# A change to a kernel

A Trainium2 kernel in raw Bass. Each change is traced through the code before it is run; then its result is given, and at the end why.

## The inputs

From the reference program:

~~~python
kernel_name = 'mk_early_fusion_embed_d1_tok_img256_r4_35f27a'
~~~

The reference program's inputs, by name, type and shape:

~~~text
x: float32 [8, 64, 64, 3]
x_txt: int32 [8, 512]
fside_BS_continuous_positions: float32 [8, 512]
L0_tok_fc0_w: float32 [3, 64]
L0_tok_fc0_b: float32 [64]
L0_tok_w1r: float32 [4, 64, 64, 16, 16]
L0_tok_w1i: float32 [4, 64, 64, 16, 16]
L0_tok_w2r: float32 [4, 64, 64, 16, 16]
L0_tok_w2i: float32 [4, 64, 64, 16, 16]
L0_tok_pw_w: float32 [4, 64, 64]
L0_tok_pw_b: float32 [4, 64]
L0_tok_gamma: float32 [4, 64]
L0_tok_beta: float32 [4, 64]
L0_tok_fc1_w: float32 [64, 128]
L0_tok_fc1_b: float32 [128]
L0_tok_fc2_w: float32 [128, 1]
L0_tok_fc2_b: float32 [1]
L0_txt_emb: float32 [64, 64]
L0_txt_locality_shapes: float32 [64, 4]
L0_txt_w1: float32 [128, 64, 7]
L0_txt_b1: float32 [128]
L0_txt_w2: float32 [64, 128, 5]
L0_txt_b2: float32 [64]
L0_txt_w3: float32 [1, 64, 3]
L0_txt_b3: float32 [1]
L0_txt_multiscale_widths: float32 [4]
L0_txt_scale_weights: float32 [4]
L0_attn_A_diag: float32 [64]
L0_attn_G_diag: float32 [64]
L0_attn_dt: float32 [64]
L0_attn_Bmat: float32 [64, 64, 2]
L0_attn_Cmat: float32 [64, 64, 2]
L0_attn_D: float32 [64]
L0_ffn_router_w1: float32 [64, 32]
L0_ffn_router_b1: float32 [32]
L0_ffn_router_w2: float32 [32, 6]
L0_ffn_router_b2: float32 [6]
L0_ffn_expert_w1: float32 [6, 64, 64]
L0_ffn_expert_b1: float32 [6, 64]
L0_ffn_expert_w2: float32 [6, 64, 64]
L0_ffn_expert_b2: float32 [6, 64]
L0_ffn_expert_w3: float32 [6, 64, 64]
L0_ffn_expert_b3: float32 [6, 64]
~~~

## The kernel

This version passes the check below. Parts that the changes do not touch are left out, as marked.

~~~python
from contextlib import ExitStack
import concourse.bass as bass
from concourse import mybir
import numpy as np
F32 = mybir.dt.float32
I32 = mybir.dt.int32
ALU = mybir.AluOpType
ACT = mybir.ActivationFunctionType
AX_X = mybir.AxisListType.X
P = 128
B, BP = 8, 4
X = Y = 64
C = D = 64
LAYERS = 4
KX, KY = 32, 16
PX = X * Y
NPAIR = X // 2
S = 512
ST = S // P
SCALES = 4
L = X + S
TILES = B * L // P
TT = B * ST
T = 16
CH = S // T
E, EP = 6, 3
EPS = 1e-5
TWO_PI_IN = 2 * np.pi * (1 - 2.0 ** -21)
NS = 8
NW = 8
WC = KX * C // 2
TILES_OF_CONSTANTS = {
# ... lines 33 to 39 left out
AT, WIDTH = {}, {}
# ... lines 41 to 46 left out
UNITS = 16
AT_STEP = {}
# ... lines 49 to 53 left out
    for _u in range(6):
        AT_STEP["out", 5 * _u + _k] = (10 + _u, _part)
AT_STEP["out", 31] = (UNITS, "p")
STEPS = KY + 2
FORWARD_X = [(2, 3), (4, 5), (6, 7), (8, 9), (10, 11), (12,), (13,), (14,), (15,)] + [()] * (STEPS - 9)
INVERSE_X = [()] * 9 + [(0, 1), (2, 3), (4, 5), (6, 7), (8, 9), (10, 11), (12, 13), (), (14, 15)]
READ_Z = [(), (0,), (1,), (2,), (3,)] + [()] * 5 + [(4, 5), (6, 7), (8, 9), (10, 11), (12, 13), (14,), (15,), ()]
ODD_POWERS = [(3, 1), (5, 3), (9, 4), (13, 3)]
POWER_ROUNDS = 8 + len(ODD_POWERS)
SCAN_AT = 23
GA = 8
def build_program(nc, xs, toks, pos, cmain, ctext, ctail, lconst, wspec, out):
    nc.disable_value_cache = True
    with ExitStack() as ctx:
        def sb(name, shape, dt=F32):
            return ctx.enter_context(nc.sbuf_tensor(name, shape, dt))
        def sem(name):
            return ctx.enter_context(nc.semaphore(name))
        hbuf = sb("hbuf", [P, BP, PX])
        abuf = sb("abuf", [P, 16, B * C])
        big = sb("big", [P, NW * WC + NS * 512])
        stage = sb("stage", [P, 6 * 512])
        tok = sb("tok", [P, TILES, D])
        amps = sb("amps", [P, TT, D])
        tv = sb("tv", [P, 12, TT])
# ... lines 79 to 90 left out
        banks = [ctx.enter_context(nc.psum_tensor(f"bank{i}", [P, 512], F32)) for i in range(8)]
        zdram = nc.dram_tensor("zdram", (KY, 8, 4, 16, 64), F32).ap()
        wring = big[:, 0:NW * WC].rearrange("p (n w) -> p n w", w=WC)
        spec = big[:, NW * WC:NW * WC + NS * 512].rearrange("p (s k b) -> p s k b", s=NS, b=B)
        af = [stage[:, 512 * i:512 * (i + 1)] for i in range(4)]
        zs = [stage[:, 512 * i:512 * (i + 1)] for i in range(2)]
        z2 = [stage[64 * (i % 2):64 * (i % 2) + 64, 512 * (2 + i // 2):512 * (3 + i // 2)] for i in range(4)]
        NY = 2
        ys = [stage[:, 512 * (4 + i):512 * (5 + i)] for i in range(NY)]
        OB = (4, 5, 6, 0, 1, 2)
        NO = len(OB)
        ab1 = abuf[:, :, :].rearrange("p a n -> p (a n)")
        hb1 = hbuf[:, :, :].rearrange("p a n -> p (a n)")
        sp1 = big[:, :]
        csts = {"main": cst, "text": ab1[:, 4608:4608 + WIDTH["text"]], "tail": ab1[:, 5632:5632 + WIDTH["tail"]]}
        def c(name, rows=slice(0, P), lo=0, n=None):
            tile, a, b = AT[name]
            return csts[tile][rows, a + lo:(b if n is None else a + lo + n)]
        xt = [big[:, NW * WC + 512 * i:NW * WC + 512 * (i + 1)] for i in range(4)]
        XB = (0, 1, 4, 5)
        const_in = sem("const_in")
        toks_in = sem("toks_in"); onehot = sem("onehot"); pad0 = sem("pad0")
        conv1_mm = sem("conv1_mm"); conv1_act = sem("conv1_act"); conv2_mm = sem("conv2_mm")
        conv2_act = sem("conv2_act"); ctx_mm = sem("ctx_mm"); emb_mm = sem("emb_mm"); emb_out = sem("emb_out")
        tvec = sem("tvec"); tact = sem("tact")
        tail_in = sem("tail_in"); text_in = sem("text_in")
        pos_in = sem("pos_in"); xd_ready = sem("xd_ready"); r_done = sem("r_done"); squared = sem("squared")
        exp_done = sem("exp_done"); sin_done = sem("sin_done"); product = sem("product"); e_free = sem("e_free")
        summed = sem("summed"); field_mm = sem("field_mm"); field_sb = sem("field_sb"); field_tr = sem("field_tr")
        field_out = sem("field_out"); vch = sem("vch"); dstep = sem("dstep"); pstep = sem("pstep")
        x_in = sem("x_in"); fc0_mm = sem("fc0_mm"); h_ready = sem("h_ready"); lc_in = sem("lc_in")
        w_in = [sem(f"w_in{i}") for i in range(NW)]
        t_mm = sem("t_mm"); xt_dve = sem("xt_dve"); xt_act = sem("xt_act"); f1_mm = sem("f1_mm"); af_dve = sem("af_dve"); af_act = sem("af_act")
        a_in = [sem(f"a_in{i}") for i in range(4)]
        f2_mm = sem("f2_mm"); s_act = sem("s_act"); s_dve = sem("s_dve"); mix_mm = sem("mix_mm")
        zs_ready = sem("zs_ready"); z_out = [sem(f"z_out{i}") for i in range(4)]
        z_in = [sem(f"z_in{i}") for i in range(4)]
        i1_mm = sem("i1_mm"); inverse_in = sem("inverse_in"); ys_ready = sem("ys_ready"); y_in = [sem(f"y_in{i}") for i in range(NY)]
        o_mm = sem("o_mm"); o_stats = sem("o_stats"); o_act = sem("o_act"); bn_dve = sem("bn_dve")
        bn_mm = sem("bn_mm"); bn_act = sem("bn_act")
        fc1_mm = sem("fc1_mm"); fc1_act = sem("fc1_act"); fc2_mm = sem("fc2_mm"); fc0_act = sem("fc0_act"); bn_rs = sem("bn_rs"); ft_ready = sem("ft_ready")
        img_in = sem("img_in")
        ln_dve = sem("ln_dve"); ln_act = sem("ln_act"); tp_mm = sem("tp_mm"); tp_out = sem("tp_out")
# ... lines 134 to 143 left out
        stored = sem("stored")
# ... lines 145 to 148 left out
        embt = sp1[:, 8192:8192 + TT * 68].rearrange("p (t e) -> p t e", e=68)
        xin = [sp1[0:6, PX * i:PX * (i + 1)] for i in range(2)]
        eb3, rb3 = (x[:, :, :].rearrange("p a n -> p (a n)").rearrange("p (t d) -> p t d", d=D) for x in (eb, rb))
        NH = 8
# ... lines 153 to 162 left out
        ph = ab1[:, 4608:4608 + 4 * P].rearrange("p (k n) -> p k n", n=P)
# ... lines 164 to 167 left out
        def power(e):
            return pm[:, 2 ** e - 1, :] if e <= 4 else ph[:, e - 5, :]
# ... lines 170 to 182 left out
        NM = EP * TILES // 4
# ... lines 184 to 187 left out
        w1t = tok
        def bc(v, n):
            return v.unsqueeze(2).to_broadcast([P, v.shape[1], n])
        def spectrum_parts(ky):
            src = banks[4 + ky % 2][:, :].rearrange("p (b k) -> p b k", b=BP)
            for part in range(2):
                for b2 in range(2):
                    yield (spec[64 * part:64 * part + 64, ky % NS, :, b2::2].rearrange("p k b -> p b k"),
                           src[64 * b2:64 * b2 + 64, :, 64 * part:64 * part + 64])
        def spectrum_room(eng, l, ky):
            eng.wait_ge(f2_mm, 16 * l + ky + 1)
            if ky >= NS:
                eng.wait_ge(mix_mm, 32 * l + NW + 2 * (ky - NS + 1))
        def rows_done(eng, l, g):
            eng.wait_ge(xt_dve, (GA + 16) * l + (2 * g + 2 if g < GA else GA + g + 1))
            if g >= GA:
                eng.wait_ge(xt_act, (16 - GA) * l + g - GA + 1)
        def y_done(eng, l, g):
            if g < GA:
                eng.wait_ge(af_dve, GA * l + g + 1)
            else:
                eng.wait_ge(af_act, (16 - GA) * l + g - GA + 1)
        def spectrum_done(eng, l, n):
            eng.wait_ge(s_dve, 8 * l + (n + 1) // 2)
            if n > 1:
                eng.wait_ge(s_act, 8 * l + n // 2)
        block = ctx.enter_context(nc.Block())
        @block.sync
        def _(sp):
            sp.dma_start(csts["text"], ctext).then_inc(text_in, 16)
            for b in range(B):
                if b >= 2:
                    sp.wait_ge(onehot, b - 1)
                sp.dma_start(toki[:, 512 * (b % 2):512 * (b % 2 + 1)], toks[b:b + 1, :].to_broadcast([P, S])
                             ).then_inc(toks_in, 16)
                sp.wait_ge(toks_in, 16 * (b + 1))
                if b in (0, 1, 3, 5):
                    bp = (b + 1) // 2
                    if bp >= 2:
                        sp.wait_ge(fc0_mm, 8 * (bp - 1))
                    sp.dma_start(xin[bp % 2], xs[bp]).then_inc(x_in, 16)
                    sp.wait_ge(x_in, 16 * (bp + 1))
            sp.dma_start(cst[:, :], cmain).then_inc(const_in, 16)
            with sp.Fori(0, LAYERS) as l:
                def weights(n):
                    used = sp.snap(32 * l + n + 1)
                    if n == 0:
                        moved = sp.snap(l + 1)
                        sp.wait_ge(inverse_in, moved)
                    sp.wait_ge(mix_mm, used)
                    sp.wait_ge(const_in, 16)
                    sp.dma_start(wring[:, n % NW, :], wspec[bass.ds(2 * KY * l + n, 1)].rearrange("l p n -> (l p) n")
                                 ).then_inc(w_in[n % NW], 16)
                def positions(i):
                    sp.dma_start(posb[:, :], pos[bass.ds(2 * l + i, 1), :].to_broadcast([P, S])).then_inc(pos_in, 16)
                for n in range(NW):
                    weights(n)
                started = sp.snap(16 * l + 1)
                halfway = sp.snap(8 * l + ST)
                sp.wait_ge(h_ready, started)
                sp.wait_ge(const_in, 16)
                positions(0)
                for g in range(16):
                    y_done(sp, l, g)
                    sp.dma_start(abuf[g::16, :, :].rearrange("p a n -> p (a n)"), af[g % 4]).then_inc(a_in[g % 4], 16)
                def z_read(ky):
                    stored, used = sp.snap(64 * (4 * l + ky // 4 + 1)), sp.snap(16 * l + ky - 3)
                    sp.wait_ge(z_out[ky % 4], stored)
                    if ky >= 4:
                        sp.wait_ge(i1_mm, used)
                    sp.dma_start(z2[ky % 4], zdram[ky].rearrange("k q (r b) o -> (k q r) (b o)", r=2)
                                 ).then_inc(z_in[ky % 4], 16)
                for step in range(STEPS):
                    if step < KY:
                        filled = sp.snap(16 * l + step + 1)
                        sp.wait_ge(zs_ready, filled)
                        for q in range(4):
                            sp.dma_start(zdram[step, :, q].rearrange("k m o -> m k o"),
# ... lines 266 to 271 left out
                    if step == 8:
                        sp.wait_ge(xd_ready, halfway)
                        sp.wait_ge(const_in, 16)
                        positions(1)
            sp.wait_ge(o_mm, 32 * LAYERS)
# ... lines 277 to 281 left out
            for b in range(B):
                sp.wait_ge(res, b + 1)
                sp.dma_start(out[b, X:L, :].rearrange("(t p) d -> p t d", p=P),
                             w1t[:, ST * b:ST * (b + 1), :]).then_inc(stored, 16)
            sp.wait_ge(res, B + 1)
            for b in range(B):
                sp.dma_start(out[b, 0:X, :], w1t[64 * (b % 2):64 * (b % 2) + 64, TT + b // 2, :]).then_inc(stored, 16)
            sp.wait_ge(stored, 32 * B)
        @block.gpsimd
        def _(pool):
            for i in range(2):
                nc.gpsimd.memset(oh[i], 0.0)
                nc.gpsimd.memset(g1[i], 0.0)
                nc.gpsimd.memset(g2[i], 0.0).then_inc(pad0, 1)
            nc.gpsimd.memset(ampr[:, 0, :], 0.0).then_inc(e_free, 1)
            nc.gpsimd.memset(ampr[:, 1, :], 0.0).then_inc(summed, 1)
            nc.gpsimd.memset(basis[:, :], 0.0).then_inc(field_mm, 1)
            nc.gpsimd.memset(fieldt[:, :], 0.0).then_inc(inverse_in, 1)
            pool.wait_ge(tvec, 1)
            G = nc.gpsimd.tensor_tensor
            with pool.Fori(0, LAYERS) as l:
                def unit_sum(m):
                    e, t = eb[:, m % 2, :], m // 2
                    pool.wait_ge(product, 16 * l + m + 1)
                    if m % 2 == 0:
                        pool.wait_ge(field_mm, 8 * l + t + 1)
                        G(basis[:, :], e[:, 0:S], e[:, S:2 * S], ALU.add).then_inc(e_free, 1)
                        nc.gpsimd.tensor_copy(ampr[:, t % 2, :], amps[:, bass.ds(8 * l + t, 1), :].rearrange("p a d -> p (a d)")
                                              ).then_inc(pstep, 1)
                    else:
                        G(e[:, 0:S], e[:, 0:S], e[:, S:2 * S], ALU.add).then_inc(pstep, 1)
                        pool.wait_ge(pstep, 16 * l + 2 * t + 2)
                        G(basis[:, :], basis[:, :], e[:, 0:S], ALU.add).then_inc(summed, 1)
                for m in range(UNITS):
                    if m == 4:
                        pool.wait_ge(h_ready, 16 * l + 16)
                        pool.dma_start(lcst[:, :], lconst[bass.ds(l, 1)].rearrange("l p n -> (l p) n")).then_inc(lc_in, 16)
                    unit_sum(m)
            for k, (w, u, t, n) in enumerate(((w1_t, un_t, tok[:, 0:TT, :], TT), (w1_i, un_i, tok[:, TT:TILES, :], TILES - TT))):
                pool.wait_ge(ln_dve, 2 * (k + 1))
                G(w, u, c("dvec").unsqueeze(1).to_broadcast([P, n, D]), ALU.mult).then_inc(pch, 1)
                pool.wait_ge(pch, k + 1)
                G(w, w, t, ALU.add).then_inc(skip, 1)
            for n in range(9):
                pool.wait_ge(gated, 4 * (n + 1))
                G(prod[n % 2][:, :, 1:4, :], prod[n % 2][:, :, 1:4, :], prod[n % 2][:, :, 4:7, :], ALU.add).then_inc(halved, 1)
        @block.vector
        def _(dve):
            links = [0]
            def link(ins):
                links[0] += 1
                ins.then_inc(vch, 1)
                dve.wait_ge(vch, links[0])
            V = nc.vector
            dve.wait_ge(text_in, 16)
            dve.wait_ge(pad0, 2)
            for b in range(B):
                i = b % 2
                dve.wait_ge(toks_in, 16 * (b + 1))
                if b >= 2:
                    dve.wait_ge(conv1_mm, b - 1)
                    dve.wait_ge(emb_mm, b - 1)
                t = toki[:, 512 * i:512 * (i + 1)]
                V.tensor_scalar(oh[i][0:64, 3:3 + S], t[0:64, :], c("vocab", slice(0, 64)), None, ALU.is_equal)
                V.tensor_scalar(oh[i][64:128, 2:2 + S], t[64:128, :], c("vocab", slice(64, 128)), None,
                                ALU.is_equal).then_inc(onehot, 1)
                if b >= 1:
                    dve.wait_ge(emb_mm, b)
                    V.tensor_copy(embt[:, ST * (b - 1):ST * b, :],
                                  banks[6][:, 0:ST * 68].rearrange("p (t e) -> p t e", e=68)).then_inc(emb_out, 1)
            dve.wait_ge(emb_mm, B)
            V.tensor_copy(embt[:, ST * (B - 1):ST * B, :],
                          banks[6][:, 0:ST * 68].rearrange("p (t e) -> p t e", e=68)).then_inc(emb_out, 1)
            dve.wait_ge(emb_out, B)
            lp = [embt[:, :, 64 + k] for k in range(4)]
            cen, ph, absw, amp, cxs = tv[:, 0], tv[:, 1], tv[:, 2], tv[:, 3], tv[:, 4]
            rw = [tv[:, 5 + s] for s in range(SCALES)]
            sw2 = tv[:, 10, 0:SCALES]
            link(V.tensor_scalar(tv[:, 9], lp[0], 0.05, None, ALU.mult))
            link(V.tensor_tensor(cen.rearrange("p (b t) -> p b t", t=ST), tv[:, 9].rearrange("p (b t) -> p b t", t=ST),
                                 c("bytepos").unsqueeze(1).to_broadcast([P, B, ST]), ALU.add))
            link(V.tensor_scalar(ph, lp[3], 0.5, 0.25, ALU.mult, ALU.add))
            link(V.tensor_scalar(tv[:, 9], lp[1], -1.0, None, ALU.mult))
            link(V.tensor_tensor(absw, lp[1], tv[:, 9], ALU.max))
            for s in range(SCALES):
                link(V.tensor_scalar(rw[s], absw, c("widths", lo=s, n=1), EPS, ALU.mult, ALU.add))
                link(V.reciprocal(rw[s], rw[s]))
            link(V.tensor_tensor(sw2, c("swts"), c("swts"), ALU.mult))
            dve.wait_ge(tact, 2)
            link(V.tensor_tensor(amp, cxs, tv[:, 11], ALU.mult))
            link(V.tensor_tensor(amps[:, :, :], embt[:, :, 0:D], bc(amp, D), ALU.mult))
            V.tensor_copy(tv[:, 9], amp).then_inc(tvec, 1)
            agd = c("agd")
            o = lambda i: co[:, i:i + 1]
            dve.wait_ge(tact, 3)
            dts = o(0)
            link(V.tensor_tensor(o(1), dts, agd[:, 0:1], ALU.mult))
            link(V.tensor_tensor(o(2), agd[:, 1:2], o(1), ALU.subtract))
            link(V.tensor_scalar(o(2), o(2), 0.0, None, ALU.max))
            link(V.tensor_tensor(o(3), o(1), o(2), ALU.add))
            link(V.tensor_tensor(o(4), o(3), o(3), ALU.mult))
# ... lines 383 to 390 left out
            link(V.memset(co[:, 10:14], 1.0))
            lo, hi = slice(0, 64), slice(64, 128)
            for col, top, bot in ((10, 8, 9), (11, 0, None), (12, 8, 0), (13, 9, None)):
                link(V.tensor_copy(co[lo, col:col + 1], co[lo, top:top + 1]))
                if bot is not None:
                    link(V.tensor_copy(co[hi, col:col + 1], co[hi, bot:bot + 1]))
            CHAINED = 32
            def basis_part(l, stage_name, step, chained):
                m, part = AT_STEP.get((stage_name, step), (0, ""))
                t, e, r = m // 2, eb[:, m % 2, :], rb[:, m % 2, :]
                def chain(ins):
                    chained[0] += 1
                    ins.then_inc(dstep, 1)
                    dve.wait_ge(dstep, CHAINED * l + chained[0])
                def of_byte(v):
                    return v[:, bass.ds(8 * l + t, 1)]
                if part == "u" and m % 2 == 0:
                    if m % 8 == 0:
                        dve.wait_ge(pos_in, 32 * l + 16 * (t // ST) + 16)
                    if m:
                        dve.wait_ge(squared, 16 * l + m)
                    V.tensor_scalar(xd[:, :], posb[:, :], of_byte(cen), None, ALU.subtract).then_inc(xd_ready, 1)
                    dve.wait_ge(xd_ready, 8 * l + t + 1)
                if "u" in part:
                    if m >= 2:
                        dve.wait_ge(product, 16 * l + m - 1)
                    for k in range(2):
                        ins = V.tensor_scalar(r[:, S * k:S * (k + 1)], xd[:, :], of_byte(rw[2 * (m % 2) + k]), of_byte(ph),
                                              ALU.mult, ALU.add)
                    chain(ins)
                if "r" in part:
                    chain(V.tensor_copy(kb[:, :].bitcast(I32), r))
                    V.tensor_tensor(r, r, kb[:, :].bitcast(I32), ALU.subtract).then_inc(r_done, 1)
                if "p" in part and m:
                    e, r = eb[:, (m - 1) % 2, :], rb[:, (m - 1) % 2, :]
                    dve.wait_ge(exp_done, 16 * l + m)
                    dve.wait_ge(sin_done, 16 * l + m)
                    for k in range(2):
                        s = 2 * ((m - 1) % 2) + k
                        ins = V.scalar_tensor_tensor(out=e[:, S * k:S * (k + 1)], in0=e[:, S * k:S * (k + 1)],
                                                     scalar=sw2[:, s:s + 1], in1=r[:, S * k:S * (k + 1)],
                                                     op0=ALU.mult, op1=ALU.mult)
                    ins.then_inc(product, 1)
# ... lines 434 to 447 left out
                def spectrum(ky):
                    spectrum_room(dve, l, ky)
                    for dst, src in spectrum_parts(ky):
                        ins = V.tensor_copy(dst, src)
                    ins.then_inc(s_dve, 1)
# ... lines 453 to 496 left out
            def power_round(i):
                dve.wait_ge(pw_mm, i)
                if i <= 8:
                    if i < 8:
                        V.tensor_copy(qm[i], banks[7][:, P:2 * P])
                    V.tensor_copy(power(i), banks[7][:, 0:P]).then_inc(pw_out, 1)
                else:
                    k, n = ODD_POWERS[i - 9]
                    V.tensor_copy(pm[:, k - 1:k - 1 + n, :], banks[7][:, 0:P * n].rearrange("p (k n) -> p k n", n=P)
                                  ).then_inc(pw_out, 1)
            im = c("cmat", lo=64, n=64)
            link(V.tensor_scalar(im, im, -1.0, None, ALU.mult))
            def layer_norm(src, dst, tmp, tiles, k):
                v = lambda i: lnv[:, i, tiles]
                link(V.reduce_sum(v(0), src, AX_X))
                link(V.tensor_scalar(v(1), v(0), 1.0 / D, None, ALU.mult))
                link(V.tensor_tensor(dst, src, bc(v(1), D), ALU.subtract))
                link(V.tensor_tensor(tmp, dst, dst, ALU.mult))
                link(V.reduce_sum(v(2), tmp, AX_X))
                V.tensor_scalar(v(3), v(2), 1.0 / D, EPS, ALU.mult, ALU.add).then_inc(ln_dve, 1)
                dve.wait_ge(ln_act, k)
                link(V.reciprocal(v(5), v(4)))
                V.tensor_tensor(dst, dst, bc(v(5), D), ALU.mult).then_inc(ln_dve, 1)
# ... lines 520 to 527 left out
            def image_tokens(half):
                dve.wait_ge(fc2_mm, 8 * (half + 1))
                for q in range(4):
                    r = slice(32 * q, 32 * q + 8)
                    ins = V.tensor_scalar(ft[half][r, :], banks[4 + half][r, :], c("fc2_b", r), None, ALU.add)
                ins.then_inc(ft_ready, 1)
            def step(j):
                dve.wait_ge(st_mm, j)
                V.tensor_tensor(sx4[:, :, :, j], banks[6][:, :].rearrange("p (g c) -> p g c", c=CH), sx4[:, :, :, j],
                                ALU.add).then_inc(st_out, 1)
            def span(i):
                if i == 0:
                    dve.wait_ge(st_out, T - 1)
                    V.tensor_copy(ends, sx4[:, :, :, T - 1]).then_inc(ke_out, 1)
                d = 2 ** i
                dve.wait_ge(ke_mm, i + 1)
                V.tensor_tensor(ends[:, :, d:CH], banks[7][:, 0:16 * (CH - d)].rearrange("p (g c) -> p g c", g=16),
                                ends[:, :, d:CH], ALU.add).then_inc(ke_out, 1)
# ... lines 546 to 602 left out
            link(V.tensor_reduce(mx, lg, axis=AX_X, op=ALU.max))
            V.tensor_tensor(lg, lg, bc(mx, E), ALU.subtract).then_inc(gate, 1)
            dve.wait_ge(gate_act, 1)
            link(V.reduce_sum(sm, pr, AX_X))
# ... lines 607 to 629 left out
            V.memset(gates[:, :, 0], 1.0)
            V.tensor_tensor(gates[:, :, 1:E + 1], gv[:, 0], gv[:, 3], ALU.add).then_inc(gate, 1)
            dve.wait_ge(gate, 3)
            for g in range(9):
                dve.wait_ge(gt_mm, g + 1)
                V.tensor_copy(gtt[:, 512 * g:512 * (g + 1)], banks[7 - g % 2][0:E, :]).then_inc(gt_out, 1)
            for n in range(10):
                if n < 9:
                    for t in range(4):
# ... lines 639 to 642 left out
                        V.tensor_tensor(prod[n % 2][:, t], banks[4 + t][:, 0:(E + 1) * D].rearrange("p (e d) -> p e d", d=D),
                                        gates[:, i, :].unsqueeze(2).to_broadcast([P, E + 1, D]), ALU.mult).then_inc(gated, 1)
                if n:
                    w = w1[:, 4 * n - 4:4 * n, :]
# ... lines 647 to 649 left out
                    dve.wait_ge(reduced, n)
                    V.tensor_tensor(w1t[:, 4 * n - 4:4 * n, :], w, h2[:, 4 * n - 4:4 * n, :], ALU.add).then_inc(res, 1)
        @block.scalar
        def _(act):
            A = nc.scalar.activation
            act.wait_ge(text_in, 16)
            act.wait_ge(pad0, 2)
            def lift(n):
                xg, bp = n % 8, n // 8
                act.wait_ge(fc0_mm, n + 1)
                A(hbuf[:, bp, 512 * xg:512 * (xg + 1)], banks[4 + n % 2][:, :], ACT.Identity,
                  bias=c("fc0_b")).then_inc(fc0_act, 1)
            for q in range(BP):
# ... lines 663 to 674 left out
                    lift(n)
            act.wait_ge(ctx_mm, BP)
            act.wait_ge(emb_out, B)
            A(tv[:, 4].rearrange("p (q i s) -> p q i s", q=BP, i=2),
              banks[7][:, 0:TT].rearrange("p (q s i) -> p q i s", q=BP, i=2), ACT.Sigmoid, bias=c("cb3")).then_inc(tact, 1)
            A(tv[:, 11], embt[:, :, 66], ACT.Sigmoid).then_inc(tact, 1)
            A(tv[:, 10, 8:9], c("agd", lo=2, n=1), ACT.Sigmoid).then_inc(tact, 1)
            act.wait_ge(fc0_act, 32)
            nc.scalar.copy(bn[:, 14:15], c("fc0_b")).then_inc(h_ready, 16)
            nc.scalar.copy(bn[:, 15:16], c("fc0_b")).then_inc(mix_mm, NW)
            def basis_part(l, stage_name, step):
                m, part = AT_STEP.get((stage_name, step), (0, ""))
                if part == "s":
                    if m % 2 == 0:
                        act.wait_ge(xd_ready, 8 * l + m // 2 + 1)
                        act.wait_ge(e_free, 8 * l + m // 2 + 1)
                    else:
                        act.wait_ge(summed, 8 * l + m // 2 + 1)
                    for k in range(2):
                        ins = A(eb[:, m % 2, S * k:S * (k + 1)], xd[:, :], ACT.Square,
                                scale=tv[:, 5 + 2 * (m % 2) + k, bass.ds(8 * l + m // 2, 1)])
                    ins.then_inc(squared, 1)
                if part == "p" and m < UNITS:
                    for f in (("exp", "sin"), ("sin", "exp"))[m % 2]:
                        if f == "exp":
                            act.wait_ge(squared, 16 * l + m + 1)
                            A(eb[:, m % 2, :], eb[:, m % 2, :], ACT.Exp, scale=-0.5).then_inc(exp_done, 1)
                        else:
                            act.wait_ge(r_done, 16 * l + m + 1)
                            A(rb[:, m % 2, :], rb[:, m % 2, :], ACT.Sin, scale=TWO_PI_IN).then_inc(sin_done, 1)
            def field_down(l, i):
                act.wait_ge(field_mm, 8 * l + 4 * i + 5)
                A(fieldt[:, :], banks[7][0:64, :], ACT.Copy).then_inc(field_sb, 1)
            def field_tokens(l, i):
                act.wait_ge(field_tr, 2 * l + i + 1)
                A(tok[:, bass.ds(8 * l + 4 * i, ST), :], banks[7][:, 0:ST * D].rearrange("p (t d) -> p t d", d=D),
                  ACT.Copy).then_inc(field_out, 1)
            with act.Fori(0, LAYERS) as l:
# ... lines 713 to 722 left out
                def spectrum(ky):
                    spectrum_room(act, l, ky)
                    for dst, src in spectrum_parts(ky):
                        ins = A(dst, src, ACT.Copy)
                    ins.then_inc(s_act, 1)
                def y_move(ky):
                    act.wait_ge(ys_ready, 16 * l + ky + 1)
                    act.dma_start(abuf[ky::16, :, :].rearrange("p a n -> p (a n)"), ys[ky % NY]).then_inc(y_in[ky % NY], 16)
                spectrum(1)
                for step in range(STEPS):
# ... lines 733 to 736 left out
                    for ky in INVERSE_X[step]:
                        act.wait_ge(i1_mm, 16 * l + ky + 1)
                        if ky >= NY:
                            act.wait_ge(y_in[ky % NY], 16 * (KY // NY * l + ky // NY))
# ... lines 741 to 760 left out
                for g in range(16):
                    px = hbuf[:, :, 256 * g:256 * (g + 1)]
                    A(px, px, ACT.Gelu, scale=bn[:, 11:12], bias=bn[:, 13:14]).then_inc(h_ready, 1)
                    if g == 2:
                        field_tokens(l, 1)
# ... lines 766 to 790 left out
            for m in range(NM + 1):
                if m < NM:
                    act.wait_ge(e1_mm, m + 1)
                    if m >= 4:
                        act.wait_ge(e2_mm, m - 3)
                    A(hr[m % 4], banks[m % 2][:, :], ACT.Relu, bias=c("eb1", lo=m % EP, n=1)).then_inc(e1_act, 1)
                if m:
                    act.wait_ge(e2_mm, m)
                    A(ha[:, 512 * (m - 1):512 * m], banks[2 + (m - 1) % 2][:, :], ACT.Relu,
                      bias=c("eb2", lo=(m - 1) % EP, n=1)).then_inc(e2_act, 1)
                if m == 1:
                    act.wait_ge(gate, 1)
# ... lines 803 to 807 left out
        def _(pe):
            mm, tr = nc.tensor.matmul, nc.tensor.transpose
            pe.wait_ge(text_in, 16)
            def lift(n):
                xg, bp = n % 8, n // 8
                if xg == 0:
                    pe.wait_ge(x_in, 16 * (bp + 1))
                if n >= 2:
                    pe.wait_ge(fc0_act, n - 1)
                mm(banks[4 + n % 2][:, :], c("fc0", slice(0, 6)), xin[bp % 2][:, 512 * xg:512 * (xg + 1)],
                   start=True, stop=True).then_inc(fc0_mm, 1)
            for q in range(BP):
                for i in range(2):
                    b = 2 * q + i
                    pe.wait_ge(onehot, b + 1)
                    if q:
                        pe.wait_ge(conv1_act, b - 1)
# ... lines 825 to 828 left out
                    if b >= 1:
                        pe.wait_ge(emb_out, b)
                    for st in range(ST):
                        ins = mm(banks[6][:, 68 * st:68 * (st + 1)], oh[i][0:64, 3 + P * st:3 + P * (st + 1)],
                                 c("emb", slice(0, 64)), start=True, stop=True)
                    ins.then_inc(emb_mm, 1)
                for n in range(8 * q, 8 * q + 4):
                    lift(n)
# ... lines 837 to 852 left out
                ins.then_inc(ctx_mm, 1)
            pe.wait_ge(const_in, 16)
            def field(l, t):
                pe.wait_ge(summed, 8 * l + t + 2)
                if t == ST:
                    pe.wait_ge(field_out, 2 * l + 1)
                mm(banks[7][0:D, :], ampr[:, t % 2, :], basis[:, :], start=(t % ST == 0), stop=(t % ST == ST - 1)
                   ).then_inc(field_mm, 1)
            def field_transpose(l, i):
                pe.wait_ge(field_sb, 2 * l + i + 1)
                for pt in range(ST):
                    ins = mm(banks[7][:, D * pt:D * (pt + 1)], fieldt[:, P * pt:P * (pt + 1)], c("ident", slice(0, D), n=D),
                             start=True, stop=True)
                ins.then_inc(field_tr, 1)
            def basis_part(l, stage_name, step):
                m, part = AT_STEP.get((stage_name, step), (0, ""))
                if "p" in part and m < UNITS and m % 2 and m >= 3:
                    field(l, (m - 3) // 2)
            with pe.Fori(0, LAYERS) as l:
                def to_rows(xp):
                    if xp % 2 == 0:
                        pe.wait_ge(h_ready, 16 * l + xp // 2 + 1)
                    if xp >= 4 and xp % 2 == 0:
                        rows_done(pe, l, xp // 2 - 2)
                    for bp in range(BP):
                        ins = tr(banks[XB[xp % 4]][:, P * bp:P * (bp + 1)], hbuf[:, bp, P * xp:P * (xp + 1)], c("ident"))
                    ins.then_inc(t_mm, 1)
# ... lines 880 to 895 left out
                def forward_x(ky):
                    if ky >= 2:
                        spectrum_done(pe, l, ky - 1)
                    for bp in range(BP):
                        ins = mm(banks[4 + ky % 2][:, P * bp:P * (bp + 1)], abuf[:, ky, P * bp:P * (bp + 1)],
                                 c("dft_x"), start=True, stop=True)
                    ins.then_inc(f2_mm, 1)
                def inverse_x(pair):
                    for ky in pair:
                        pe.wait_ge(z_in[ky % 4], 16 * (4 * l + ky // 4 + 1))
                    lo = 512 * (2 + pair[0] // 2 % 2)
                    for ky in pair:
                        if ky >= 2:
                            pe.wait_ge(ys_ready, 16 * l + ky - 1)
                        mm(banks[2 + ky % 2][:, :], c("idft_x", lo=P * (ky % 2), n=P), stage[:, lo:lo + 512],
                           start=True, stop=True).then_inc(i1_mm, 1)
                def pointwise(q):
                    xg, bp = q // BP, q % BP
                    mm(banks[OB[q % NO]][:, :], lcst[:, 0:P], hbuf[:, bp, 512 * xg:512 * (xg + 1)], start=True, stop=False)
                forward_x(0)
                forward_x(1)
                for ky in range(STEPS):
                    for nxt in FORWARD_X[ky]:
                        forward_x(nxt)
                    if ky < KY:
# ... lines 921 to 923 left out
                        for half in range(2):
                            n = 2 * ky + half
                            pe.wait_ge(w_in[n % NW], 16 * (2 * KY // NW * l + n // NW + 1))
                            for k in range(4 * half, 4 * half + 4):
                                for q in range(4):
# ... lines 929 to 935 left out
                    if ky >= KY:
                        if ky == KY:
                            pe.wait_ge(lc_in, 16 * (l + 1))
                            pe.wait_ge(zs_ready, 16 * (l + 1))
                        for q in range(2 * (ky - KY), 2 * (ky - KY) + 2):
# ... lines 941 to 1017 left out
            def head2(k):
                half, xg = k // 8, k % 8
                pe.wait_ge(fc1_act, 4 * k + 4)
                for q in range(4):
                    ins = mm(banks[4 + half][32 * q:32 * q + 8, :], c("fc2", lo=7 - xg, n=8), hid[(4 * k + q) % NH],
                             start=(xg == 0), stop=(xg == 7))
                ins.then_inc(fc2_mm, 1)
# ... lines 1025 to 1083 left out
            def cols(n):
                return u2t[:, 512 * n:512 * (n + 1)]
# ... lines 1086 to 1096 left out
            def gates_to_rows():
                pe.wait_ge(gate, 3)
                for g in range(9):
                    if g >= 2:
                        pe.wait_ge(gt_out, g - 1)
                    for k in range(4):
                        ins = tr(banks[7 - g % 2][0:E, P * k:P * (k + 1)], gates[:, 4 * g + k, 1:E + 1], c("ident"))
                    ins.then_inc(gt_mm, 1)
                pe.wait_ge(gt_out, 9)
            def outputs(n):
                for t in range(4):
                    if n:
                        pe.wait_ge(gated, 4 * (n - 1) + t + 1)
                    for k in range(EP):
                        m = EP * n + k
                        mm(banks[4 + t][:, D + P * k:D + P * (k + 1)], ha[:, 512 * m + P * t:512 * m + P * (t + 1)],
                           c("ew3", lo=P * k, n=P), start=True, stop=True)
                    mm(banks[4 + t][:, 0:D], gtt[:, 512 * n + P * t:512 * n + P * (t + 1)],
                       c("eb3", slice(64, 70)), start=True, stop=True).then_inc(e3_mm, 1)
# ... lines 1116 to 1137 left out
    ky = np.arange(KY)
# ... lines 1139 to 1161 left out
def kernel(**inputs):
# ... lines 1163 to 1171 left out
    def put(name, v, row=0, col=0):
        v = v.reshape(v.shape[0], -1)
        tile, lo, _ = AT[name]
        lo += col
        csts[tile][row:row + v.shape[0], lo:lo + v.shape[1]] = v
    dft_y, dft_x, idft_x, idft_y = spectra()
# ... lines 1178 to 1204 left out
    put("cb1", tx["b1"][:, None]); put("cb2", np.tile(tx["b2"][:, None], (2, 1)))
# ... lines 1206 to 1214 left out
    put("rw1", ff["router_w1"]); put("rb1", np.tile(ff["router_b1"][:, None], (4, 1)))
# ... lines 1216 to 1228 left out
    xs = a["x"].reshape(BP, 2, PX, 3).transpose(0, 1, 3, 2).reshape(BP, 6, PX)
# ... lines 1230 to 1233 left out
    args = [nc.dram_tensor(k, v.shape, mybir.dt.from_np(v.dtype), kind="ExternalInput").ap() for k, v in arrays.items()]
    out = nc.dram_tensor("out", (B, L, D), F32, kind="ExternalOutput").ap()
# ... lines 1236 to 1239 left out
~~~

## The check

Each version is built for the chip and then run in the instruction-level simulator with its race detector on. The run must end, and the outputs must be finite and agree with the reference within bounds. A version can fail by a data race, a semaphore race, a deadlock, NaN or inf, wrong values, a read of memory that it has not written, or a refusal by the build. The simulator fills memory that was never written with NaN and refuses most reads of bytes that still belong to an earlier tile.

## Change 1, to the kernel above

~~~diff
--- before.py
+++ after.py
@@ -57,7 +57,7 @@
 STEPS = KY + 2
 FORWARD_X = [(2, 3), (4, 5), (6, 7), (8, 9), (10, 11), (12,), (13,), (14,), (15,)] + [()] * (STEPS - 9)
 INVERSE_X = [()] * 9 + [(0, 1), (2, 3), (4, 5), (6, 7), (8, 9), (10, 11), (12, 13), (), (14, 15)]
-READ_Z = [(), (0,), (1,), (2,), (3,)] + [()] * 5 + [(4, 5), (6, 7), (8, 9), (10, 11), (12, 13), (14,), (15,), ()]
+READ_Z = [(), (0,), (1,), (2,), (3,), (), (), (), (), (4, 5), (6, 7), (8, 9), (10, 11), (12,), (13,), (14,), (15,), ()]
 ODD_POWERS = [(3, 1), (5, 3), (9, 4), (13, 3)]
 POWER_ROUNDS = 8 + len(ODD_POWERS)
 SCAN_AT = 23
@@ -94,7 +94,8 @@
         spec = big[:, NW * WC:NW * WC + NS * 512].rearrange("p (s k b) -> p s k b", s=NS, b=B)
         af = [stage[:, 512 * i:512 * (i + 1)] for i in range(4)]
         zs = [stage[:, 512 * i:512 * (i + 1)] for i in range(2)]
-        z2 = [stage[64 * (i % 2):64 * (i % 2) + 64, 512 * (2 + i // 2):512 * (3 + i // 2)] for i in range(4)]
+        z2 = [stage[:, 512 * (2 + i):512 * (3 + i)] for i in range(2)]
+        z2 += [big[:, NW * WC + 512 * i:NW * WC + 512 * (i + 1)] for i in range(6)]
         NY = 2
         ys = [stage[:, 512 * (4 + i):512 * (5 + i)] for i in range(NY)]
         OB = (4, 5, 6, 0, 1, 2)
@@ -109,7 +110,7 @@
         xt = [big[:, NW * WC + 512 * i:NW * WC + 512 * (i + 1)] for i in range(4)]
         XB = (0, 1, 4, 5)
         const_in = sem("const_in")
-        toks_in = sem("toks_in"); onehot = sem("onehot"); pad0 = sem("pad0")
+        toks_in = [sem(f"toks_in{i}") for i in range(2)]; onehot = sem("onehot"); pad0 = sem("pad0")
         conv1_mm = sem("conv1_mm"); conv1_act = sem("conv1_act"); conv2_mm = sem("conv2_mm")
         conv2_act = sem("conv2_act"); ctx_mm = sem("ctx_mm"); emb_mm = sem("emb_mm"); emb_out = sem("emb_out")
         tvec = sem("tvec"); tact = sem("tact")
@@ -118,7 +119,7 @@
         exp_done = sem("exp_done"); sin_done = sem("sin_done"); product = sem("product"); e_free = sem("e_free")
         summed = sem("summed"); field_mm = sem("field_mm"); field_sb = sem("field_sb"); field_tr = sem("field_tr")
         field_out = sem("field_out"); vch = sem("vch"); dstep = sem("dstep"); pstep = sem("pstep")
-        x_in = sem("x_in"); fc0_mm = sem("fc0_mm"); h_ready = sem("h_ready"); lc_in = sem("lc_in")
+        x_in = [sem(f"x_in{i}") for i in range(2)]; fc0_mm = sem("fc0_mm"); h_ready = sem("h_ready"); lc_in = sem("lc_in")
         w_in = [sem(f"w_in{i}") for i in range(NW)]
         t_mm = sem("t_mm"); xt_dve = sem("xt_dve"); xt_act = sem("xt_act"); f1_mm = sem("f1_mm"); af_dve = sem("af_dve"); af_act = sem("af_act")
         a_in = [sem(f"a_in{i}") for i in range(4)]
@@ -215,18 +216,25 @@
         @block.sync
         def _(sp):
             sp.dma_start(csts["text"], ctext).then_inc(text_in, 16)
-            for b in range(B):
+            def ids(b):
                 if b >= 2:
                     sp.wait_ge(onehot, b - 1)
                 sp.dma_start(toki[:, 512 * (b % 2):512 * (b % 2 + 1)], toks[b:b + 1, :].to_broadcast([P, S])
-                             ).then_inc(toks_in, 16)
-                sp.wait_ge(toks_in, 16 * (b + 1))
-                if b in (0, 1, 3, 5):
-                    bp = (b + 1) // 2
-                    if bp >= 2:
-                        sp.wait_ge(fc0_mm, 8 * (bp - 1))
-                    sp.dma_start(xin[bp % 2], xs[bp]).then_inc(x_in, 16)
-                    sp.wait_ge(x_in, 16 * (bp + 1))
+                             ).then_inc(toks_in[b % 2], 16)
+            def image(bp):
+                if bp >= 2:
+                    sp.wait_ge(fc0_mm, 8 * (bp - 1))
+                sp.dma_start(xin[bp % 2], xs[bp]).then_inc(x_in[bp % 2], 16)
+            ids(0)
+            ids(1)
+            image(0)
+            image(1)
+            for b in range(2, 6):
+                ids(b)
+            image(2)
+            ids(6)
+            ids(7)
+            image(3)
             sp.dma_start(cst[:, :], cmain).then_inc(const_in, 16)
             with sp.Fori(0, LAYERS) as l:
                 def weights(n):
@@ -251,12 +259,11 @@
                     y_done(sp, l, g)
                     sp.dma_start(abuf[g::16, :, :].rearrange("p a n -> p (a n)"), af[g % 4]).then_inc(a_in[g % 4], 16)
                 def z_read(ky):
-                    stored, used = sp.snap(64 * (4 * l + ky // 4 + 1)), sp.snap(16 * l + ky - 3)
+                    stored = sp.snap(64 * (4 * l + ky // 4 + 1))
                     sp.wait_ge(z_out[ky % 4], stored)
-                    if ky >= 4:
-                        sp.wait_ge(i1_mm, used)
-                    sp.dma_start(z2[ky % 4], zdram[ky].rearrange("k q (r b) o -> (k q r) (b o)", r=2)
-                                 ).then_inc(z_in[ky % 4], 16)
+                    sp.wait_ge(const_in, 16)
+                    sp.dma_start(z2[ky // 2][64 * (ky % 2):64 * (ky % 2) + 64, :],
+                                 zdram[ky].rearrange("k q (r b) o -> (k q r) (b o)", r=2)).then_inc(z_in[ky % 4], 16)
                 for step in range(STEPS):
                     if step < KY:
                         filled = sp.snap(16 * l + step + 1)
@@ -335,9 +342,9 @@
             V = nc.vector
             dve.wait_ge(text_in, 16)
             dve.wait_ge(pad0, 2)
-            for b in range(B):
+            def one_hots(b):
                 i = b % 2
-                dve.wait_ge(toks_in, 16 * (b + 1))
+                dve.wait_ge(toks_in[i], 16 * (b // 2 + 1))
                 if b >= 2:
                     dve.wait_ge(conv1_mm, b - 1)
                     dve.wait_ge(emb_mm, b - 1)
@@ -349,31 +356,11 @@
                     dve.wait_ge(emb_mm, b)
                     V.tensor_copy(embt[:, ST * (b - 1):ST * b, :],
                                   banks[6][:, 0:ST * 68].rearrange("p (t e) -> p t e", e=68)).then_inc(emb_out, 1)
-            dve.wait_ge(emb_mm, B)
-            V.tensor_copy(embt[:, ST * (B - 1):ST * B, :],
-                          banks[6][:, 0:ST * 68].rearrange("p (t e) -> p t e", e=68)).then_inc(emb_out, 1)
-            dve.wait_ge(emb_out, B)
-            lp = [embt[:, :, 64 + k] for k in range(4)]
-            cen, ph, absw, amp, cxs = tv[:, 0], tv[:, 1], tv[:, 2], tv[:, 3], tv[:, 4]
-            rw = [tv[:, 5 + s] for s in range(SCALES)]
-            sw2 = tv[:, 10, 0:SCALES]
-            link(V.tensor_scalar(tv[:, 9], lp[0], 0.05, None, ALU.mult))
-            link(V.tensor_tensor(cen.rearrange("p (b t) -> p b t", t=ST), tv[:, 9].rearrange("p (b t) -> p b t", t=ST),
-                                 c("bytepos").unsqueeze(1).to_broadcast([P, B, ST]), ALU.add))
-            link(V.tensor_scalar(ph, lp[3], 0.5, 0.25, ALU.mult, ALU.add))
-            link(V.tensor_scalar(tv[:, 9], lp[1], -1.0, None, ALU.mult))
-            link(V.tensor_tensor(absw, lp[1], tv[:, 9], ALU.max))
-            for s in range(SCALES):
-                link(V.tensor_scalar(rw[s], absw, c("widths", lo=s, n=1), EPS, ALU.mult, ALU.add))
-                link(V.reciprocal(rw[s], rw[s]))
-            link(V.tensor_tensor(sw2, c("swts"), c("swts"), ALU.mult))
-            dve.wait_ge(tact, 2)
-            link(V.tensor_tensor(amp, cxs, tv[:, 11], ALU.mult))
-            link(V.tensor_tensor(amps[:, :, :], embt[:, :, 0:D], bc(amp, D), ALU.mult))
-            V.tensor_copy(tv[:, 9], amp).then_inc(tvec, 1)
+            one_hots(0)
+            one_hots(1)
             agd = c("agd")
             o = lambda i: co[:, i:i + 1]
-            dve.wait_ge(tact, 3)
+            dve.wait_ge(tact, 1)
             dts = o(0)
             link(V.tensor_tensor(o(1), dts, agd[:, 0:1], ALU.mult))
             link(V.tensor_tensor(o(2), agd[:, 1:2], o(1), ALU.subtract))
@@ -394,6 +381,30 @@
                 link(V.tensor_copy(co[lo, col:col + 1], co[lo, top:top + 1]))
                 if bot is not None:
                     link(V.tensor_copy(co[hi, col:col + 1], co[hi, bot:bot + 1]))
+            for b in range(2, B):
+                one_hots(b)
+            dve.wait_ge(emb_mm, B)
+            V.tensor_copy(embt[:, ST * (B - 1):ST * B, :],
+                          banks[6][:, 0:ST * 68].rearrange("p (t e) -> p t e", e=68)).then_inc(emb_out, 1)
+            dve.wait_ge(emb_out, B)
+            lp = [embt[:, :, 64 + k] for k in range(4)]
+            cen, ph, absw, amp, cxs = tv[:, 0], tv[:, 1], tv[:, 2], tv[:, 3], tv[:, 4]
+            rw = [tv[:, 5 + s] for s in range(SCALES)]
+            sw2 = tv[:, 10, 0:SCALES]
+            link(V.tensor_scalar(tv[:, 9], lp[0], 0.05, None, ALU.mult))
+            link(V.tensor_tensor(cen.rearrange("p (b t) -> p b t", t=ST), tv[:, 9].rearrange("p (b t) -> p b t", t=ST),
+                                 c("bytepos").unsqueeze(1).to_broadcast([P, B, ST]), ALU.add))
+            link(V.tensor_scalar(ph, lp[3], 0.5, 0.25, ALU.mult, ALU.add))
+            link(V.tensor_scalar(tv[:, 9], lp[1], -1.0, None, ALU.mult))
+            link(V.tensor_tensor(absw, lp[1], tv[:, 9], ALU.max))
+            for s in range(SCALES):
+                link(V.tensor_scalar(rw[s], absw, c("widths", lo=s, n=1), EPS, ALU.mult, ALU.add))
+                link(V.reciprocal(rw[s], rw[s]))
+            link(V.tensor_tensor(sw2, c("swts"), c("swts"), ALU.mult))
+            dve.wait_ge(tact, 3)
+            link(V.tensor_tensor(amp, cxs, tv[:, 11], ALU.mult))
+            link(V.tensor_tensor(amps[:, :, :], embt[:, :, 0:D], bc(amp, D), ALU.mult))
+            V.tensor_copy(tv[:, 9], amp).then_inc(tvec, 1)
             CHAINED = 32
             def basis_part(l, stage_name, step, chained):
                 m, part = AT_STEP.get((stage_name, step), (0, ""))
@@ -653,6 +664,7 @@
         def _(act):
             A = nc.scalar.activation
             act.wait_ge(text_in, 16)
+            A(tv[:, 10, 8:9], c("agd", lo=2, n=1), ACT.Sigmoid).then_inc(tact, 1)
             act.wait_ge(pad0, 2)
             def lift(n):
                 xg, bp = n % 8, n // 8
@@ -678,7 +690,6 @@
             A(tv[:, 4].rearrange("p (q i s) -> p q i s", q=BP, i=2),
               banks[7][:, 0:TT].rearrange("p (q s i) -> p q i s", q=BP, i=2), ACT.Sigmoid, bias=c("cb3")).then_inc(tact, 1)
             A(tv[:, 11], embt[:, :, 66], ACT.Sigmoid).then_inc(tact, 1)
-            A(tv[:, 10, 8:9], c("agd", lo=2, n=1), ACT.Sigmoid).then_inc(tact, 1)
             act.wait_ge(fc0_act, 32)
             nc.scalar.copy(bn[:, 14:15], c("fc0_b")).then_inc(h_ready, 16)
             nc.scalar.copy(bn[:, 15:16], c("fc0_b")).then_inc(mix_mm, NW)
@@ -811,7 +822,7 @@
             def lift(n):
                 xg, bp = n % 8, n // 8
                 if xg == 0:
-                    pe.wait_ge(x_in, 16 * (bp + 1))
+                    pe.wait_ge(x_in[bp % 2], 16 * (bp // 2 + 1))
                 if n >= 2:
                     pe.wait_ge(fc0_act, n - 1)
                 mm(banks[4 + n % 2][:, :], c("fc0", slice(0, 6)), xin[bp % 2][:, 512 * xg:512 * (xg + 1)],
@@ -903,11 +914,10 @@
                 def inverse_x(pair):
                     for ky in pair:
                         pe.wait_ge(z_in[ky % 4], 16 * (4 * l + ky // 4 + 1))
-                    lo = 512 * (2 + pair[0] // 2 % 2)
                     for ky in pair:
                         if ky >= 2:
                             pe.wait_ge(ys_ready, 16 * l + ky - 1)
-                        mm(banks[2 + ky % 2][:, :], c("idft_x", lo=P * (ky % 2), n=P), stage[:, lo:lo + 512],
+                        mm(banks[2 + ky % 2][:, :], c("idft_x", lo=P * (ky % 2), n=P), z2[ky // 2],
                            start=True, stop=True).then_inc(i1_mm, 1)
                 def pointwise(q):
                     xg, bp = q // BP, q % BP
~~~

### Trace

1. The diff, hunk by hunk.
- `READ_Z`: reads (4,5) move from step 10 to 9, (6,7) to 10, (8,9) to 11, (10,11) to 12, (12) to 13 and (13) stays at 14. Length is still 18.
- `z2`: eight 128-row tiles. Two are in `stage[:, 1024:2048]`, six in `big` at 8192 + 512*i.
- `toks_in` and `x_in`: each becomes two semaphores.
- sync: prologue order; completion waits dropped.
- `z_read`: the `i1_mm` wait is dropped, a `const_in` wait is added, and the destination is `z2[ky // 2]` by half. `z_in[ky % 4]` stays.
- vector: `one_hots`; the `co` block moves between batches 1 and 2; the `tact` thresholds change.
- scalar: the `agd` Sigmoid goes first.
- tensor: `lift` waits on the split semaphore; `inverse_x` reads `z2[ky // 2]`.

2. Prologue loads. Can one `toks_in` wait see two DMAs? `ids(2)` waits `onehot >= 1`. That increment follows vector's wait `toks_in[0] >= 16`, so DMA 0 has fully landed before DMA 2 starts. `ids(7)` needs `onehot >= 6`, after batch 5 consumed `toks_in[1]` at 48; its own value is 64. `image(2)` waits `fc0_mm >= 8`, which follows PE's `x_in[0] >= 16`; `image(3)` waits 16, after `x_in[1] >= 16`. Both counters are clean.

3. Can the new order stall? `ids(0)`, `ids(1)`, `image(0)` and `image(1)` need no progress elsewhere. Lifts 0 to 3 need only image 0. `ids(5)` needs `onehot >= 4`, that is batch 3, whose vector waits include `conv1_mm >= 2` and `emb_mm >= 2`. Lift 16 sits in q=2 after batches 4 and 5; `image(2)` follows `ids(5)`, so no printed cycle appears. `image(3)` needs lifts 8 to 15, which need only image 1.

4. The moved `co` block. Scalar's first Sigmoid needs only `text_in` and raises `tact` to 1, so vector's `tact >= 1` covers `dts`. The next two Sigmoids bring it to 3, which vector awaits before `cxs` and `tv[:, 11]`. `link` numbers itself at trace time, so moving the block keeps its counts consistent. `one_hots(1)` waits `emb_mm >= 1`, reachable from batch 0. `co`'s definition and part of its arithmetic are left out.

5. Addresses of the new `z2`. WC = 32*64/2 = 1024, so NW*WC = 8192, the start of `spec`. `z2[2]` to `z2[7]` are spec slots 0 to 5. Does a read overwrite a spectrum still needed? At step 9 the sync queue waits `zs_ready >= 16*l + 10`, implying the mix of ky 9. Slot 0 last held ky 8, whose mix is earlier on PE, where matmuls complete in program order. Step 11 puts 8 and 9 in slot 2 (last ky 10, mix 11 done). Step 13 puts 12 in slot 4 (last ky 12, mix 13 done). Step 15 puts 14 in slot 5 (last ky 13). The reuse rests on the hidden but named `zs_ready` producer following its mix.

6. The next layer's row writes into slots 0 to 3 follow `t_mm`, from PE transposes after this layer's inverse matmuls. `inverse_x` reads all 128 partitions of a tile after both `z_in` waits of the pair, so neither half is unwritten. SBUF is a legal moving operand, and each half starts at partition 0 or 64.

7. `z_out` at read time: can store 8 fill the wait for store 4? Stores 4 and 8 share `z_out[0]`. `zs` has two slots, so its producer should await store 4 before refilling for ky 6; that line is left out. Nothing in the diff weakens it.

8. `z_in` deserves the same count. Reads 0, 4, 8 and 12 share `z_in[0]`. PE's first wait in layer 0 is `z_in[0] >= 16` for ky 0. Formerly read 4 also waited `i1_mm >= 1`, raised by the matmul that follows this PE wait, so read 4 could not begin until read 0 had been consumed. The new code deletes that wait. What now holds read 4 back? Only sync's step order: `zs_ready >= 10`, `z_out[0] >= 128` and `const_in`. None says read 0 has landed.

9. Does `zs_ready >= 10` imply PE passed `z_in[0] >= 16`? `INVERSE_X[9]` is (0,1). In PE's step loop, only `FORWARD_X` precedes `if ky < KY:`. `INVERSE_X[17]` is (14,15), and step 17 does not enter that branch. The call serving step 17 must therefore stand after the mix branch. The exact call is left out, but this places inverse 0 after mix 9 on PE, unless the hidden lines call it from two places. Mix 9 can then raise `mix_mm`, `zs_ready` reaches 10, and sync issues read 4 while PE has still to evaluate its wait for read 0.

10. Could the `zs_ready` producer itself wait for `i1_mm`? Its lines are left out. Scalar evacuates the inverse banks after `i1_mm`; if it also produced `zs` after that in the same step, the order would be restored. A producer on vector, or on scalar before the inverse evacuation, gives no such edge.

11. Middle and late trips. Read 8 at step 11 meets inverse (4,5) at step 11: PE's wait is `z_in[0] >= 32`, and reads 4 and 8 may both be adding. Reads 6 and 7 at step 10 meet inverse (2,3) at step 10. Reads 14 and 15 trail by a step: inverse (10,11) is at step 14, and read 14 at step 15 follows mix 15, so those are ordered.

12. The Trainium skill's DMA page warns that two DMAs in flight sharing one semaphore can satisfy a wait with the later DMA's early increments, and asks for one semaphore per in-flight slot. It also says completion is not FIFO per issuing engine. The eight new tiles remove the data reuse hazard, while the four `z_in` counters still carry overlapping reads.

13. Weighing: the prologue and slot reuse close. The surviving fault is the wait on `z_in[0]` at inverse 0, first at step 9 of layer 0, which increments of reads 0 and 4 can jointly meet. It is a semaphore fault before it is a stale read. The remaining doubt is the hidden `zs` producer. The forecast is a semaphore race.

Verdict before the run: it fails with a semaphore race (chance of passing: 25 in 100).

### Result

The version failed with a semaphore race.

~~~text
SemaphoreRace: SP (I-842) increments semaphore 164:z_in0 from 32 to 48 and is not ordered after PE (I-10148)'s wait for it >= 32, which can be met by SP (I-728) (incremented it to 32) and also by this update: on hardware the wait may pass after either.
~~~

## Trying a fix

Step 11 found this fault. The message names its first pair: PE's layer 0 wait for read 4 is `z_in[0] >= 32`, and read 8 is the update from 32 to 48. The shared counter `z_in[ky % 4]` is what the dropped `i1_mm` wait had protected.

~~~diff
--- before.py
+++ after.py
@@ -126,5 +126,5 @@
         f2_mm = sem("f2_mm"); s_act = sem("s_act"); s_dve = sem("s_dve"); mix_mm = sem("mix_mm")
         zs_ready = sem("zs_ready"); z_out = [sem(f"z_out{i}") for i in range(4)]
-        z_in = [sem(f"z_in{i}") for i in range(4)]
+        z_in = [sem(f"z_in{i}") for i in range(8)]
         i1_mm = sem("i1_mm"); inverse_in = sem("inverse_in"); ys_ready = sem("ys_ready"); y_in = [sem(f"y_in{i}") for i in range(NY)]
         o_mm = sem("o_mm"); o_stats = sem("o_stats"); o_act = sem("o_act"); bn_dve = sem("bn_dve")
@@ -264,5 +264,5 @@
                     sp.wait_ge(const_in, 16)
                     sp.dma_start(z2[ky // 2][64 * (ky % 2):64 * (ky % 2) + 64, :],
-                                 zdram[ky].rearrange("k q (r b) o -> (k q r) (b o)", r=2)).then_inc(z_in[ky % 4], 16)
+                                 zdram[ky].rearrange("k q (r b) o -> (k q r) (b o)", r=2)).then_inc(z_in[ky % 8], 16)
                 for step in range(STEPS):
                     if step < KY:
@@ -914,5 +914,5 @@
                 def inverse_x(pair):
                     for ky in pair:
-                        pe.wait_ge(z_in[ky % 4], 16 * (4 * l + ky // 4 + 1))
+                        pe.wait_ge(z_in[ky % 8], 16 * (2 * l + ky // 8 + 1))
                     for ky in pair:
                         if ky >= 2:
~~~

Reads 8 to 15 now share counters only with reads 0 to 7. Read 8 needs mix 11, while PE's wait for read 0 stands in step 9; the other pairs have at least two steps too. Each counter rises by 32 per layer, as `2 * l` counts. Four semaphores are added and no wait, so a new deadlock is unlikely. The left-out lines could still use the old counts, or hide a second fault. Chance of passing: 86 in 100.

The patched version passed the check.

The pass confirms that a separate counter for each of reads 0 to 7 ends the reported race; no run was made on a chip. The patch cures the fault, adds no wait and gives up four more semaphores. That read 8 follows mix 11 rests on the left-out `zs_ready` producer, and that PE's wait for read 0 precedes it rests on the left-out inverse call. The three edits were run only together.

## Why change 1 failed

The rule is in the message and in the Trainium skill's DMA page: increments of two DMAs in flight can jointly fill a wait. Before the change `z_read` waited `i1_mm` at `16 * l + ky - 3`, 5 for read 8. The fifth inverse matmul is ky 4, issued after PE's wait for its read. A chip would be at risk: early increments of read 8 could pass that wait before read 4 has landed, leaving a stale operand (not run).

The trace in hindsight. The forecast was right. Steps 11 and 12 decide it, and step 11 gives the reported pair. Step 13 puts the first failure at reads 0 and 4, which the message does not bear out.

Step 8 is very likely false where it says "None says read 0 has landed". Read 4 waits for store 4 on `z_out[0]`, and store 4 is issued on the same queue after read 0. By the Trainium skill's DMA page a completion increment lands only after every earlier write of its DMA engine. If both transfers use the same engines, read 4 is therefore ordered after the increments of read 0 that PE's wait counted, and that makes its own increments safe. The same holds for reads 2 and 6 in step 11. Read 8 has no such order: the store it waits for, store 8, is issued before read 4. This explanation is inferred; the message does not state it.

Step 3 is false where it says "`image(3)` needs lifts 8 to 15, which need only image 1". Those lifts also wait `fc0_act`, and lifts 8 to 11 stand on PE after batches 2 and 3 with their `onehot` waits. Its "Lifts 0 to 3 need only image 0" is false in the same way: lifts 2 and 3 wait `fc0_act`, and all four stand on PE after batches 0 and 1. The conclusion stands.

Step 9 rests on left-out lines for the place of the inverse call. The doubt of step 10 is settled for reads 4 and 8: the `zs_ready` producer gives no order there. The `z_out` doubt of step 7 rests on left-out lines; the patched version leaves those semaphores alone and passes.

To carry over. When a change removes a buffer-reuse wait because each transfer now has its own tile, check whether that wait also kept apart two DMAs on one semaphore, and recount which transfers can be in flight for each semaphore.
